# A change to a kernel

A Trainium2 kernel in raw Bass. Each change is traced through the code before it is run; then its result is given, and at the end why.

## The kernel

This version passes the check below. Parts that the changes do not touch are left out, as marked.

~~~python
import numpy as np
import concourse.bass as bass
from concourse import mybir
from contextlib import ExitStack
F32 = mybir.dt.float32
I32 = mybir.dt.int32
I16 = mybir.dt.int16
BF16 = mybir.dt.bfloat16
ALU = mybir.AluOpType
ACT = mybir.ActivationFunctionType
AX = mybir.AxisListType
P = 128
# ... lines 13 to 15 left out
D = 256
KD = D // P
EDGES = 200000
GT = 8
RING = 4
GROUPS = RING * -(-EDGES // (P * GT * RING))
ECOLS = GROUPS * GT
ROUNDS = GROUPS // RING
HEAVY = 6
WIDE = 4
WINDOWS = HEAVY * P // WIDE
PER_BLOCK = P // WIDE
PER_TURN = 4
TURNS = PER_BLOCK // PER_TURN
# ... lines 30 to 34 left out
ROUNDS_MIX = 2
assert all(sum(gs) == RING for _, _, parts, _ in STAGES for _, _, gs in parts)
ROUNDS_HEAVY = sum((b1 - b0) * (sum((j1 - j0) // len(gs) for j0, j1, gs in parts) + 1) for b0, b1, parts, _ in STAGES)
KV_BLOCK = TURNS
RCOLS = TILES * WIDE
UNROLL = 3
SETS = 2
assert RING % SETS == 0
# ... lines 43 to 46 left out
MIXED = -(-TILES // (ROUNDS_MIX * RING - 2))
# ... lines 48 to 63 left out
TOPK = 2
SLOT_TILES = 2 * -(-((ROWS * TOPK + E * (P - 1)) // P) // 2)
# ... lines 66 to 82 left out
class Arena:
    def __init__(self, tensor):
        self.tensor, self.at = tensor, 0
    def take(self, *shape, dtype=F32):
        n = int(np.prod(shape))
        view = self.tensor[:, self.at:self.at + n]
        self.at += n
# ... lines 90 to 128 left out
def graph_layer(nc, x, src, dst, dst_fwd, dst_rev, ew, w_self, w_nb, gnn_bias, w_q, w_kv, w_o, b_out, w_g, b_g, w_1, b_1, w_2, b_2, out):
    ctx = ExitStack()
    with ctx:
        def sb(name, shape, dt=F32):
            return ctx.enter_context(nc.sbuf_tensor(name, shape, dt))
        def ps(name, cols):
            return ctx.enter_context(nc.psum_tensor(name, [P, cols], F32))
        def sem(name):
            return ctx.enter_context(nc.semaphore(name))
# ... lines 138 to 144 left out
        before = sb("before", [P, P])
# ... lines 146 to 158 left out
        wtab = sb("wtab", [1, 2 * (WINDOWS + PER_TURN)], I32)
        zeros = sb("zeros", [P, P], BF16)
        ones_b = sb("ones_b", [P, 2], BF16)
        R_ = sb("R_", [P, PER_TURN * UNROLL * RCOLS])
# ... lines 163 to 179 left out
        at_dst = early.at
# ... lines 181 to 185 left out
        edges = big[:, at_dst + ECOLS:early.at].rearrange("p (a c) -> p a c", a=3)
        cur = early.take(PER_TURN * 3 * UNROLL).rearrange("p (s a c) -> p s a c", s=PER_TURN, a=3)
        S = early.take(SETS * GT, P)
        L = early.take(PER_TURN * UNROLL, P)
        cols = early.take(2, RING * GT)
# ... lines 191 to 193 left out
        idxs = early.take(RING * GT, dtype=I32)
# ... lines 195 to 202 left out
        at_G = early.at
        G = early.take(RING, GT, D)
        at_A = early.at
        A = early.take(TILES, P)
        assert early.at <= big.shape[1] - PAIRS * P, early.at
        dsti = nlo[:, 0:ECOLS].bitcast(I32)
        early.at = at_G
# ... lines 210 to 215 left out
        assert early.at <= at_A
        early.at = at_A
        dfwd = early.take(CHUNKJ * P, dtype=I32)
        drev = early.take(CHUNKJ * P, dtype=I32)
        early.at = at_A
        below, above = (early.take(CHUNKJ * WINDOWS // 2).bitcast(BF16).rearrange("p (j w) -> p j w", j=CHUNKJ)
                        for _ in range(2))
        assert early.at <= at_A + TILES * P
        ends = Arena(sq)
        wrow = ends.take(5, WINDOWS)
        assert ends.at <= 2 * INNER
# ... lines 227 to 232 left out
        assert ends.at <= 2 * INNER
        early.at = KEPT - PART * D
# ... lines 235 to 242 left out
        assert early.at == big.shape[1], early.at
# ... lines 244 to 251 left out
        psBB = ctx.enter_context(nc.psum_tensor("psBB", [P, 2, 512], F32))
        psB = [psBB[:, i, :] for i in range(2)]
        psC = [ps(f"psC{i}", 512) for i in range(2)]
# ... lines 255 to 258 left out
        def wait_apart(eng, *waits):
            for w, v in waits:
                wait(eng, w, v)
            if any(not isinstance(v, int) for _, v in waits):
                eng.sem_inc(passed, 1)
        def within(v, low, high):
            return nc.s_assert_within(v, low, high, skip_runtime_bounds_check_because="it follows from the tables")
# ... lines 266 to 270 left out
        def counts_of(eng, name, words, low, high):
            values = []
            for i, v in enumerate(words):
# ... lines 274 to 276 left out
                values.append(within(eng.snap(held[eng.engine, name, i]), low, high))
            return values
        def groups_of(eng, g, n):
            words = loaded(eng, gtab[0:1, bass.ds(g * 3, 3 * n + 1)])
            first = counts_of(eng, "first", words[0::3], 1, GROUPS * TILES + 1)
            return [(first[j], within(words[3 * j + 1], 0, TILES - 1), within(words[3 * j + 2], 0, P - 1), first[j + 1])
                    for j in range(n)]
        def ends_of(eng, g, n):
            words = counts_of(eng, "first", loaded(eng, gtab[0:1, bass.ds(g * 3, n + 1, 3)]), 1, GROUPS * TILES + 1)
            return [(words[j], words[j + 1]) for j in range(n)]
        def rounds_of(eng, body, end):
            first = 0
            for b0, b1, parts, tiles in STAGES:
                per_block = sum((j1 - j0) // len(gs) for j0, j1, gs in parts) + 1
                with eng.Fori(b0, b1) as b:
                    at = first - b0 * per_block
                    for j0, j1, gs in parts:
                        n = len(gs)
                        with eng.Fori(j0 // n, j1 // n) as k:
                            turns = [(g, k * n + u) if n > 1 else (g, k) for u, g in enumerate(gs)]
                            body(b, turns, b * per_block + k + (at - j0 // n))
                        at += (j1 - j0) // n
                    end(b, b * per_block + at, [b * KV_BLOCK + TURNS + u for u in range(tiles)])
                first += (b1 - b0) * per_block
        def windows_of(eng, W, n=PER_TURN, q0=0):
            words = loaded(eng, wtab[0:1, bass.ds(W * 2, 2 * n + 2 * PER_TURN - 1)])
            turns = WINDOWS * ECOLS
            begin = counts_of(eng, "begin", words[0::2], 1, turns)
            return [((q0 + j) % PER_TURN, begin[j], within(words[2 * j + 1], 0, ECOLS), begin[j + PER_TURN]) for j in range(n)]
# ... lines 306 to 333 left out
        with nc.Block() as block:
# ... lines 335 to 350 left out
            def _(pool):
# ... lines 352 to 365 left out
                nc.gpsimd.iota(wfirst.bitcast(I32).rearrange("p (b j i) -> p b j i", b=HEAVY, j=TURNS),
                               pattern=[[P, HEAVY], [WIDE, TURNS], [WIDE * TURNS, PER_TURN]], base=0,
                               channel_multiplier=0).then_inc(k_more, 1)
                nc.gpsimd.iota(index.bitcast(I32), pattern=[[1, RCOLS]], base=0, channel_multiplier=0).then_inc(k_more, 1)
                nc.gpsimd.memset(zeros[:, :], 0.0).then_inc(k_more, 1)
# ... lines 371 to 420 left out
            def _(dve):
                step = Steps(dve, v1)
                dve.wait_ge(k_done, 9)
                def stats(c):
# ... lines 425 to 429 left out
                    dve.sem_inc(stats1, 1)
                def norms(first, end):
                    for t in range(first, end):
# ... lines 433 to 451 left out
                dve.sem_inc(rng_cols, 1)
# ... lines 453 to 462 left out
                dve.sem_inc(rng_red, 1)
# ... lines 464 to 468 left out
                lo, hi, cnt, total, zero, big_ = (grow[0:1, i, :] for i in range(6))
                step(nc.vector.tensor_copy(lo, psE[0:1, 0:GROUPS]))
                step(nc.vector.tensor_copy(hi, psE[0:1, GROUPS:2 * GROUPS]))
                rmax, rscan, rall = (rrow[0:1, i, :] for i in range(3))
                step(nc.vector.tensor_reduce(rmax, hi.rearrange("p (r s) -> p r s", s=RING), AX.X, ALU.max))
# ... lines 474 to 478 left out
                step(nc.vector.tensor_scalar(rall[:, 1:2], rall[:, 0:1], float(RING), None, ALU.mult))
                step(nc.vector.tensor_scalar(lo, lo, float(HEAVY * P), None, ALU.max))
                step(nc.vector.tensor_scalar(hi, hi, float(HEAVY * P), None, ALU.max))
                dve.sem_inc(lo_ready, 1)
                norms(21, 25)
                stats(4)
                step(nc.vector.tensor_tensor(cnt, hi, lo, ALU.subtract))
# ... lines 486 to 512 left out
                dve.sem_inc(reach, 1)
# ... lines 514 to 516 left out
                low_lanes = psC[1][:, 0:GROUPS].unsqueeze(2).to_broadcast([P, GROUPS, GT])
# ... lines 518 to 533 left out
                dve.sem_inc(reach_excl, 1)
# ... lines 535 to 548 left out
            def _(pe):
# ... lines 550 to 565 left out
                def turns(first, end):
                    for t in range(first, end):
# ... lines 568 to 584 left out
                nc.tensor.matmul(psC[1][:, 0:GROUPS], ones[0:1, :], grow[0:1, 0, :], start=True, stop=True).then_inc(low_row, 1)
# ... lines 586 to 601 left out
        gathered = [sem(f"gathered{s}") for s in range(RING)]
        group_used, cols_ready = sem("group_used"), sem("cols_ready")
        v2, v2k, ps_free = (sem(n) for n in ("v2", "v2k", "ps_free"))
        s_ready, pair_used = [sem(f"s_ready{t}") for t in range(GT)], sem("pair_used")
# ... lines 606 to 609 left out
        abs_ready, cur_ready = ([sem(f"{n}{q}") for q in range(PER_TURN)] for n in ("abs_ready", "cur_ready"))
        next_lanes = sem("next_lanes")
        l_ready, r_ready, lr_used = ([sem(f"{n}{q}") for q in range(PER_TURN)] for n in ("l_ready", "r_ready", "lr_used"))
# ... lines 613 to 619 left out
        mark = [p[:, 2 * RCOLS:2 * RCOLS + 1] for p in (psD, psE)]
        A_quarters = A.rearrange("p h (i l) -> p i h l", i=PER_TURN)
        def odd(v):
            return v - (v >> 1) * 2
        whole = psC[1][:, 0:D]
# ... lines 625 to 629 left out
        mixed = [psC[0], psC[1], psA[0], psA[1], psD, psE]
        late_steps = 0
        with nc.Block() as block:
# ... lines 633 to 665 left out
            def _(pool):
                r0 = pool.value_load(r0tab[0:1, 0:1], min_val=0, max_val=ROUNDS - LIGHT_LEAST)
                HALF = RING * GT // 2
                def take_sources(r, h):
                    nc.gpsimd.tensor_copy(idxs[:, h * HALF:(h + 1) * HALF],
                                          srcs[:, bass.ds(r * (RING * GT) + h * HALF, HALF)]).then_inc(idx_ready, 1)
                def gather_round(i, later):
                    for s in range(RING):
                        if s == 1:
                            if later:
                                wait_apart(pool, (gathered[2], i * (16 * GT)), (gathered[3], i * (16 * GT)))
                            take_sources(within(pool.snap(r0 + i), 0, ROUNDS - 1), 1)
                        if s == 3:
                            wait_apart(pool, (gathered[0], i * (16 * GT) + 16 * GT), (gathered[1], i * (16 * GT) + 16 * GT))
                            take_sources(within(pool.snap(r0 + i + 1), 0, ROUNDS), 0)
                        wait_apart(pool,
                                   (idx_ready, i * 2 + s // 2 + 1),
                                   (group_used, i * RING + s + 1))
# ... lines 684 to 690 left out
                rounds = within(pool.snap(pool.snap(ROUNDS - r0) & MASK), LIGHT_LEAST, ROUNDS)
# ... lines 692 to 694 left out
            def _(act):
                act.wait_ge(tables, 1)
                chunks = act.alloc_register("chunks")
                def select_source(q, pb, f, end):
                    act.reg_mov(chunks, f - pb * UNROLL)
                    with act.Fori(pb, end) as turn:
                        c = within(act.snap(chunks) + turn * UNROLL, 0, ECOLS)
                        act.wait_ge(l_ready[q], act.snap(turn * 2))
# ... lines 703 to 705 left out
                        for t in range(UNROLL - 1):
                            act.wait_ge(lr_used[q], act.snap(turn * UNROLL + t))
                            act.wait_ge(abs_ready[q], act.snap(turn * 2 + t))
                            nc.scalar.activation(L[:, q * UNROLL + t, :], apart[q][:, t, :], ACT.Relu,
                                                 bias=ones[:, 0:1], scale=-1.0).then_inc(l_ready[q], 1)
                def evict(b, p, turn, place):
# ... lines 712 to 714 left out
                    at = within(act.snap(place * WIDE), 0, TURNS * WIDE - WIDE)
                    nc.scalar.activation(A_quarters[:, 2 * p:2 * p + 2, :, bass.ds(at, WIDE)],
# ... lines 717 to 728 left out
                def turn_of(b, j, more):
                    W = b * PER_BLOCK + j * PER_TURN
                    kt = b * KV_BLOCK + j
                    four = windows_of(act, W + 2, PER_TURN if more else 2, 2)
# ... lines 733 to 746 left out
                            turn_of(b, j, True)
                        turn_of(b, TURNS - 1, False)
                        for u in range(tiles):
                            square(b * KV_BLOCK + TURNS + u)
                            root(b * KV_BLOCK + TURNS + u)
            @block.vector
            def _(dve):
                step = Steps(dve, v2)
                for free in (ps_free, kvn_ready, apply_added):
                    dve.sem_inc(free, 1)
                dve.sem_inc(pair_used, SETS)
                for q in range(PER_TURN):
                    dve.sem_inc(abs_ready[q], 1)
                    dve.sem_inc(l_ready[q], 2)
                    dve.sem_inc(r_ready[q], UNROLL)
                    dve.sem_inc(lr_used[q], 2 * UNROLL - 1)
                low = lambda v: v[0:CHUNKP, :]
                shape = [CHUNKP, CHUNKJ, WINDOWS]
                at_window = lambda v: low(v).unsqueeze(1).to_broadcast(shape)
                at_chunk = lambda v: low(v).unsqueeze(2).to_broadcast(shape)
                step(nc.vector.tensor_tensor(below[0:CHUNKP], at_window(wfirst), at_chunk(pmax), ALU.is_gt))
                step(nc.vector.tensor_tensor(above[0:CHUNKP], at_chunk(pmin), at_window(wfirst), ALU.is_ge))
                dve.sem_inc(counts, 1)
                dve.wait_ge(kw_in, 16)
                for k in range(KD):
                    w = per_head(wkv[:, k, :])
                    step(nc.vector.tensor_reduce(wmean[:, k, :], w, AX.X, ALU.add))
                    step(nc.vector.tensor_scalar(wmean[:, k, :], wmean[:, k, :], 1.0 / DH, None, ALU.mult))
                    step(nc.vector.tensor_tensor(w, w, wmean[:, k, :].unsqueeze(2).to_broadcast([P, 2 * HEADS, DH]),
                                                 ALU.subtract))
                step(nc.vector.memset(shift[:, :], 0.0))
                step(nc.vector.tensor_scalar(shift[:, 1::2], wfirst, float(QUAD // WIDE), None, ALU.mult))
                step(nc.vector.memset(S[:, 0:PAIRS, :], 0.0))
                step(nc.vector.memset(psBB[:, :, 0:D], 0.0))
                dve.sem_inc(v2k, 1)
                r0 = dve.value_load(r0tab[0:1, 0:1], min_val=0, max_val=ROUNDS - LIGHT_LEAST)
                dve.wait_ge(counts_row, 1)
                f, c, turns, scan, tmp = (wrow[0:1, i, :] for i in range(5))
                zero = nil[0:1, :]
                step(nc.vector.memset(zero, 0.0))
                step(nc.vector.tensor_copy(f, psD[0:1, 0:WINDOWS]))
                step(nc.vector.scalar_tensor_tensor(out=c, in0=psE[0:1, 0:WINDOWS], scalar=-1.0, in1=f,
                                                    op0=ALU.mult, op1=ALU.subtract))
                step(nc.vector.tensor_scalar(c, c, float(ECOLS), 1.0, ALU.add, ALU.max))
                step(nc.vector.tensor_scalar(c, c, float(UNROLL - 1), 683.0, ALU.add, ALU.mult))
                step(nc.vector.tensor_copy(tmp.bitcast(I32), c))
                step(nc.vector.tensor_scalar(tmp.bitcast(I32), tmp.bitcast(I32), 11, None, ALU.arith_shift_right))
                step(nc.vector.tensor_copy(turns, tmp.bitcast(I32)))
                by_word = wtab[0:1, :].rearrange("p (w c) -> p w c", c=2)
                for q in range(PER_TURN):
                    mine = turns[:, q::PER_TURN]
                    step(nc.vector.tensor_tensor_scan(scan[:, q::PER_TURN], zero[:, q::PER_TURN], mine, 1.0, ALU.add, ALU.add))
                step(nc.vector.memset(wtab[0:1, 0:2 * PER_TURN], 1))
                step(nc.vector.tensor_copy(by_word[:, PER_TURN:, 0], scan))
                step(nc.vector.memset(by_word[:, WINDOWS:, 1], 0))
                step(nc.vector.tensor_copy(by_word[:, 0:WINDOWS, 1], f))
                dve.sem_inc(tables, 1)
                dve.sem_inc(kv_w, 1)
                dve.wait_ge(dots_mm, 1)
                block_due, lane_due, block_before, lane_before, chunks, window, again, pair_due = (dve.alloc_register(n) for n in (
                    "block_due", "lane_due", "block_before", "lane_before", "chunks", "window", "again", "pair_due"))
                for register, value in ((block_due, HEAVY), (lane_due, 0), (block_before, HEAVY), (lane_before, 0)):
                    dve.reg_mov(register, value)
                def add_sum(n):
                    dve.wait_ge(ps_free, n)
                    b = within(dve.snap(block_due), 0, TILES - 1)
                    q = bass.ds(within(dve.snap(lane_due), 0, P - 1), 1)
                    total = psBB[:, within(odd(n), 0, 1), 0:D]
                    nc.vector.scalar_tensor_tensor(out=acc[:, b, :], in0=total, scalar=since[:, q], in1=acc[:, b, :],
                                                   op0=ALU.mult, op1=ALU.add)
                    nc.vector.scalar_tensor_tensor(out=acc[:, b + 1, :], in0=total, scalar=before[:, q], in1=acc[:, b + 1, :],
                                                   op0=ALU.mult, op1=ALU.add).then_inc(ps_free, 1)
                    dve.reg_mov(block_due, dve.snap(block_before))
                    dve.reg_mov(lane_due, dve.snap(lane_before))
                def groups_from(r):
                    g = within(dve.snap(r0 * RING + r * RING), 0, GROUPS - RING)
                    groups = groups_of(dve, g, RING)
                    dve.wait_ge(ps_free, groups[0][0])
                    nc.vector.tensor_copy(cols, dst_wts[:, :, bass.ds(g * GT, RING * GT)]).then_inc(cols_ready, 1)
                    wait_apart(dve, (cols_ready, r + 1))
# ... lines 827 to 834 stand in the diff
                        dve.wait_ge(pair_used, dve.snap(pair_due))
                        add_sum(n)
                        dve.reg_mov(block_before, within(n - first + block, 0, TILES - 1))
                        dve.reg_mov(lane_before, lane)
                        for t in range(GT):
                            c = s * GT + t
                            nc.vector.tensor_scalar(S[:, s % SETS * GT + t, :], index[:, 0:P],
                                                    cols[:, 0, c:c + 1], cols[:, 1, c:c + 1],
                                                    ALU.is_equal, ALU.mult).then_inc(s_ready[t], 1)
                        dve.wait_ge(s_ready[GT - 1], n)
                        nc.vector.tensor_scalar(mine, mine, -float(P), None, ALU.add).then_inc(next_lanes, 1)
                        dve.wait_ge(next_lanes, n)
                def select_place(W, q, pb, f, end):
                    s = q % 2
                    dve.reg_mov(chunks, f - pb * UNROLL)
                    dve.reg_mov(window, W * 2 + 2 * q)
                    with dve.Fori(pb, end) as turn:
                        c = within(dve.snap(chunks) + turn * UNROLL, 0, ECOLS)
                        moved = shift[:, bass.ds(within(dve.snap(window), 0, 2 * WINDOWS - 2), 3)]
                        dve.wait_ge(r_ready[q], dve.snap(turn * UNROLL))
                        nc.vector.tensor_tensor(cur[:, q, :, :], edges[:, :, bass.ds(c, UNROLL)],
                                                moved.unsqueeze(2).to_broadcast([P, 3, UNROLL]), ALU.subtract).then_inc(cur_ready[q], 1)
                        dve.wait_ge(cur_ready[q], turn)
                        for t in range(UNROLL):
                            dve.wait_ge(lr_used[q], dve.snap(turn * UNROLL + t))
                            if t == UNROLL - 1:
                                nc.vector.tensor_scalar(L[:, q * UNROLL + t, :], iota[:, :], cur[:, q, 2, t:t + 1], 0.0,
                                                        ALU.add, ALU.is_equal)
                            nc.vector.tensor_scalar(R[:, q * UNROLL + t, :], index, cur[:, q, 1, t:t + 1],
                                                    cur[:, q, 0, t:t + 1], ALU.is_equal, ALU.mult).then_inc(r_ready[q], 1)
                def head_sums(kt):
                    dve.wait_ge(kv_sq, kt * 2 + 2)
                    nc.vector.tensor_reduce(kvs[:, 0, :], per_head(sq), AX.X, ALU.add).then_inc(v2k, 1)
                def add_bias(b, end, n):
                    mine = acc[:, bass.ds(b * BIASED, n), :]
                    dve.wait_ge(ps_free, end)
                    nc.vector.tensor_tensor(mine, mine, bias[:, :].unsqueeze(1).to_broadcast([P, n, D]),
                                            ALU.add).then_inc(biased, 1)
                    wait_apart(dve, (biased, b + 1))
                def normalise(kt):
                    dve.wait_ge(kv_std, kt + 1)
                    nc.vector.reciprocal(kvs[:, 2, :], kvs[:, 1, :]).then_inc(v2k, 1)
                    wait_apart(dve,
                               (v2k, kt * 2 + 3),
                               (dots_mm, kt + 1))
                    for c in range(2):
                        nc.vector.tensor_tensor(
                            per_head(kvn[:, c * INNER:(c + 1) * INNER]), per_head(psA[c][:, :]),
                            kvs[:, 2, c * HEADS:(c + 1) * HEADS].unsqueeze(2).to_broadcast([P, HEADS, DH]),
                            ALU.mult).then_inc(kvn_ready, 1)
                def body(b, turns, r):
                    groups = iter(groups_from(r))
                    for g, j in turns:
                        kt = b * KV_BLOCK + j
                        W = b * PER_BLOCK + j * PER_TURN
                        select_node(*next(groups))
                        four = windows_of(dve, W)
                        for q in range(PER_TURN):
                            if q and q % (PER_TURN // g) == 0:
                                select_node(*next(groups))
                            if q == 2:
                                head_sums(kt)
                            select_place(W, *four[q])
                        normalise(kt)
                def end_block(b, r, tiles):
                    groups = groups_from(r)
                    select_node(*groups[0])
                    for kt in tiles:
                        head_sums(kt)
                        normalise(kt)
                    select_node(*groups[1])
                    select_node(*groups[2])
                    select_node(*groups[3])
                    add_bias(b, groups[3][4], BIASED + len(tiles))
                    dve.wait_ge(applied, b + 2)
                    nc.vector.tensor_tensor(acc[:, b, :], acc[:, b, :], whole, ALU.add).then_inc(apply_added, 1)
                rounds_of(dve, body, end_block)
                late = Steps(dve, v3)
                def keep_dots():
                    dve.wait_ge(dots_mm, TILES + 1)
                    late(nc.vector.tensor_copy(flat(dots), psC[0][:, :]))
                    late(nc.vector.memset(dots[0:DH, :, DH:P], 0.0))
                    late(nc.vector.memset(dots[DH:P, :, 0:DH], 0.0))
                    dve.sem_inc(masked, 1)
                def keep_dwo():
                    dve.wait_ge(dwo_mm, 1)
                    for i in range(2):
                        late(nc.vector.tensor_copy(flat(dwo[:, 2 * i:2 * i + 2, :]), psA[i][:, :]))
                    dve.sem_inc(dwo_ready, 1)
                def keep_m():
                    dve.wait_ge(m_mm, 1)
                    dve.wait_ge(m_in, 48)
                    for c, got in enumerate((psD, psE)):
                        late(nc.vector.scalar_tensor_tensor(out=mtot[:, c, :], in0=got[:, 0:D], scalar=1.0 / NODES,
                                                            in1=ws[:, c, :], op0=ALU.mult, op1=ALU.add))
                    dve.sem_inc(m_ready, 1)
                def add_mixed(first, end):
                    dve.wait_ge(ps_free, end)
                    for t in range(first, min(first + MIXED, TILES)):
                        dve.wait_ge(x1_mm, t + 1)
                        nc.vector.tensor_tensor(acc[:, t, :], acc[:, t, :], mixed[t % len(mixed)][:, 0:D],
                                                ALU.add).then_inc(x1_add, 1)
                    dve.wait_ge(x1_add, min(first + MIXED, TILES))
                    dve.sem_inc(passed, 1)
                at = 0
                for r in range(ROUNDS_MIX):
                    for s, *group in groups_from(ROUNDS_HEAVY + r):
                        select_node(s, *group)
                        if at == 0:
                            keep_dots()
                        elif at == 1:
                            keep_dwo()
                        elif at == 2:
                            keep_m()
                            add_mixed(0, group[3])
                        else:
                            add_mixed((at - 2) * MIXED, group[3])
                        at += 1
                nonlocal late_steps
                late_steps = late.n
                rounds = within(dve.snap(dve.snap(ROUNDS - r0) & MASK), LIGHT_LEAST, ROUNDS)
                with dve.Fori(ROUNDS_HEAVY + ROUNDS_MIX, rounds) as r:
                    for group in groups_from(r):
                        select_node(*group)
                pairs = dve.value_load(gtab[0:1, 3 * GROUPS:3 * GROUPS + 1], min_val=1, max_val=GROUPS * TILES + 1)
                for n in (pairs, pairs + 1):
                    wait_apart(dve, (pair_used, n))
                    add_sum(n)
                wait_apart(dve, (ps_free, pairs + 2))
                dve.wait_ge(v2, step.n)
            @block.tensor
            def _(pe):
                pe.sem_inc(kv_mm, 1)
# ... lines 968 to 974 stand in the diff
                    for j in range(CHUNKJ):
                        last = nc.tensor.matmul(out_[0:1, 0:WINDOWS], ones_b[0:CHUNKP, 0:1], v[0:CHUNKP, j, :],
                                                start=(j == 0), stop=(j == CHUNKJ - 1))
                last.then_inc(counts_row, 1)
                pe.wait_ge(kv_w, 1)
                blank = S[:, 0:PAIRS, :].rearrange("p t q -> p (t q)")
                nc.tensor.matmul(psC[0][:, :], ident[:, :], blank, start=True, stop=False).then_inc(dots_mm, 1)
                def groups_from(r):
                    g = within(pe.snap(r0 * RING + r * RING), 0, GROUPS - RING)
                    full = pe.snap(r * (16 * GT) + 16 * GT)
                    return [(s, full, *group) for s, group in enumerate(ends_of(pe, g, RING))]
                def sum_group(s, full, first, end):
                    with pe.Fori(first, end) as n:
                        pe.wait_ge(ps_free, pe.snap(n + 1))
                        bank = within(odd(n), 0, 1)
                        pe.wait_ge(gathered[s], full)
                        for t in range(GT):
                            pe.wait_ge(s_ready[t], n)
# ... lines 993 to 998 stand in the diff
                def sum_window(q, pb, f, end):
                    with pe.Fori(pb, end) as turn:
                        for t in range(UNROLL):
                            if t < UNROLL - 1:
                                pe.wait_ge(l_ready[q], pe.snap(turn * 2 + t + 1))
                            pe.wait_ge(r_ready[q], pe.snap(turn * UNROLL + t + 1))
                            nc.tensor.matmul(part[q // 2][:, q % 2, :], L[:, q * UNROLL + t, :], R[:, q * UNROLL + t, :],
                                             start=False, stop=False).then_inc(lr_used[q], 1)
                def close_pair(p):
                    nc.tensor.matmul(mark[p], zeros[:, :], zeros[:, 0:1], start=False, stop=True).then_inc(summed[p], 1)
                def keys_values(kt):
                    wait_apart(pe,
                               (xk_in, kt * 16 + 16),
                               (kvn_ready, kt * 2 + 1))
                    for c in range(2):
                        for k in range(KD):
                            last = nc.tensor.matmul(psA[c][:, :], xk[:, k, :], wkv[:, k, c * INNER:(c + 1) * INNER],
                                                    start=(k == 0), stop=(k == KD - 1))
                    last.then_inc(kv_mm, 1)
                def add_dots(kt, stop=False):
                    pe.wait_ge(kvn_ready, kt * 2 + 3)
                    for h in range(PAIRS):
                        cols = slice(h * P, (h + 1) * P)
                        last = nc.tensor.matmul(psC[0][:, cols], kvn[:, INNER + h * P:INNER + (h + 1) * P],
                                                kvn[:, cols], start=False, stop=stop and h == PAIRS - 1)
                    last.then_inc(dots_mm, 1)
                def apply(b, hi):
                    pe.wait_ge(sup_in[hi % STREAM], b * (16 * (TILES // STREAM)) + 16 * (hi // STREAM) + 16)
                    nc.tensor.matmul(whole, A[:, hi, :], sup_s[hi % STREAM],
                                     start=(hi == 0), stop=(hi == TILES - 1)).then_inc(sup_used, 1)
                def body(b, turns, r):
                    groups = None
                    for g, j in turns:
                        W = b * PER_BLOCK + j * PER_TURN
                        kt = b * KV_BLOCK + j
                        keys_values(kt)
# ... lines 1035 to 1044 stand in the diff
                        add_dots(kt)
                def end_block(b, r, tiles):
                    for kt in tiles:
                        keys_values(kt)
                    groups = groups_from(r)
                    sum_group(*groups[0])
                    wait_apart(pe,
                               (evicted, b * (PER_BLOCK // 2) + PER_BLOCK // 2 + 2),
# ... lines 1053 to 1067 stand in the diff
                    pe.sem_inc(applied, 1)
                rounds_of(pe, body, end_block)
                def dots_out():
                    pe.wait_ge(m_in, 48)
                    pe.wait_ge(masked, 1)
                    for h in range(PAIRS):
                        last = nc.tensor.matmul(psA[h // 2][:, (h % 2) * D:(h % 2 + 1) * D], dots[:, h, :], wo[:, h, :],
                                                start=True, stop=True)
                    last.then_inc(dwo_mm, 1)
                def query_dots_out():
                    pe.wait_ge(dwo_ready, 1)
                    for c, out_ in enumerate((psD, psE)):
# ... lines 1080 to 1087 stand in the diff
                    wait(pe, x1_add, t - len(mixed) + 1)
# ... lines 1089 to 1094 stand in the diff
                    for group in groups_from(ROUNDS_HEAVY + r):
                        sum_group(*group)
                        if at == 0:
                            dots_out()
                        elif at == 1:
# ... lines 1100 to 1111 stand in the diff
        xn2_out = xT_out + sup_out
        stored = [16 * (TILES // DEEP + (s % DEEP == 0)) for s in range(RING3)]
        xn3 = [xn[:, s, :] for s in range(DEEP)] + [R_[:, s * D:(s + 1) * D] for s in range(RING3 - DEEP)]
        ew_in, b2_in, tok_ready, dummy_ready = sem("ew_in"), sem("b2_in"), sem("tok_ready"), sem("dummy_ready")
        places, inv_ready, inv_ph, inv_mm = (sem(n) for n in ("places", "inv_ready", "inv_ph", "inv_mm"))
        inv_L_ready = sem("inv_L_ready")
        route = Arena(accs)
        TE = (TILES, E)
        lg, eq, cand, one1, one2, lg2, both_, ta, tb, exc, slot = (route.take(*TE) for _ in range(11))
        m1, m2, i1, gapv, gexp, den = (route.take(TILES) for _ in range(6))
        te, tc, td, base = (route.take(E) for _ in range(4))
        te_i = route.take(E, dtype=I32)
        trow = route.take(2, SLOT_TILES)
        nt_i = route.take(4, dtype=I32)
        posf = route.take(TILES)
        inv = Arena(accs)
        inv_L = inv.take(2, INV * P)
        inv_R = inv.take(2, INV * 2 * SLOT_TILES)
        inv_H = inv.take(2, INV * SLOT_TILES)
        inv.at = max(inv.at, route.at)
        prob, tok1 = inv.take(TOPK, TILES), inv.take(TOPK, TILES)
        hi, lo = inv.take(TOPK, TILES), inv.take(TOPK, TILES)
        pos_i, hl_i = inv.take(TOPK, TILES, dtype=I32), inv.take(TOPK, TILES, dtype=I32)
        spare = inv.take(2, SLOT_TILES)
        b2 = accs[:, accs.shape[1] - E * D:].rearrange("p (e d) -> p e d", e=E)
        assert inv.at <= accs.shape[1] - E * D, inv.at
        wts_e = big[:, :].rearrange("p (e n) -> p e n", e=E)
        with nc.Block() as block:
            @block.sync
            def _(sp):
                def store(u):
                    sp.wait_ge(xn3_ready, u + 1)
                    sp.dma_start(xn2_d[u * P:(u + 1) * P, :], xn3[u % RING3]).then_inc(xn2_out[u % RING3], 16)
                def store_x1(c):
                    sp.dma_start(rows(out[0:ROWS, :])[:, PART * c:PART * (c + 1), :],
                                 acc[:, PART * c:PART * (c + 1), :]).then_inc(x1_out, 16)
                sp.wait_ge(dummy_ready, 1)
                sp.dma_start(out[ROWS:, :], sup[:, 0, :]).then_inc(x1_out, 16)
                for t in range(TILES):
                    if t % PART == 0:
                        store_x1(t // PART)
                    store(t)
                sp.wait_ge(x1_out, 16 * 8)
                for s in range(RING3):
                    sp.wait_ge(xn2_out[s], stored[s] + 16 * (TILES // RING3 + (s == 0)))
                sp.wait_ge(xn3_ready, TILES)
                sp.dma_start(b2, b_2.partition_broadcast(P)).then_inc(b2_in, 16)
                sp.wait_ge(b2_in, 16)
            @block.gpsimd
            def _(pool):
                def load_expert(e):
                    pool.dma_start(wts_e[:, e, 0:KD * H].rearrange("p (k h) -> p k h", k=KD),
                                   w_1[e, :, :].rearrange("(k p) h -> p k h", p=P)).then_inc(ew_in, 16)
                    pool.dma_start(wts_e[:, e, KD * H:].rearrange("p (j d) -> p j d", j=HJ),
                                   w_2[e, :, :].rearrange("(j p) d -> p j d", p=P)).then_inc(ew_in, 16)
                nc.gpsimd.memset(sup[:, 0, :], 0.0).then_inc(dummy_ready, 1)
                pool.wait_ge(x1_out, 16 * 8)
                pool.wait_ge(xn3_ready, TILES)
                for k in range(TOPK):
                    nc.gpsimd.iota(pos_i[:, k, :], pattern=[[P, TILES]], base=1, channel_multiplier=1).then_inc(tok_ready, 1)
                nc.gpsimd.iota(hl_i[:, 0, 0:1], pattern=[[0, 1]], base=1 + ROWS, channel_multiplier=1).then_inc(tok_ready, 1)
                pool.wait_ge(tok_ready, 3)
                nc.gpsimd.tensor_copy(flat(tok1), flat(pos_i)).then_inc(tok_ready, 1)
                nc.gpsimd.tensor_copy(rown[:, :], hl_i[:, 0, 0:1]).then_inc(tok_ready, 1)
                for e in range(E):
                    load_expert(e)
                pool.wait_ge(ew_in, 16 * 2 * E)
            @block.scalar
            def _(act):
                def root(c):
                    act.wait_ge(stats3, c + 1)
                    part = slice(PART * c, PART * (c + 1))
                    nc.scalar.activation(std[:, part], var[:, part], ACT.Sqrt, bias=epsc[:, :], scale=1.0).then_inc(std3, 1)
                def evacuate(u):
                    act.wait_ge(turned, u + 1)
                    wait(act, gate_mm, u - 1)
                    nc.scalar.activation(flat(xT[:, u % 2, :, :]), psA[u % 2][:, 0:D], ACT.Copy).then_inc(xT3_ready, 1)
                for t in range(PART - 1, TILES + LAG):
                    if t % PART == PART - 1 and t < TILES:
                        root(t // PART)
# ... lines 1192 to 1196 left out
                for i in range(INVS):
# ... lines 1198 to 1200 left out
                    for q in range(INV):
                        at = (2 * q + 1) * SLOT_TILES
                        nc.scalar.activation(inv_R[:, i % 2, at:at + SLOT_TILES],
# ... lines 1204 to 1206 left out
            def _(dve):
# ... lines 1208 to 1221 left out
                for t in range(TILES + LAG):
# ... lines 1223 to 1227 left out
                    if t < TILES:
                        stats(t)
                        if t % PART == PART - 1:
                            dve.wait_ge(v3b, PART * (c + 1))
                            moments(step, slice(PART * c, PART * (c + 1)))
                            dve.sem_inc(stats3, 1)
# ... lines 1234 to 1253 left out
                dve.sem_inc(gap, 1)
                step(nc.vector.tensor_tensor(both_, one1, one2, ALU.add))
                dve.sem_inc(chosen, 1)
# ... lines 1257 to 1261 left out
                step(nc.vector.tensor_copy(flat(ta), psC[1][:, 0:TILES * E]))
# ... lines 1263 to 1267 left out
                step(nc.vector.tensor_tensor(flat(exc), flat(a), psC[1][:, 0:TILES * E], ALU.subtract))
# ... lines 1269 to 1280 left out
                step(nc.vector.tensor_tensor(flat(slot), flat(exc), psC[0][:, 0:TILES * E], ALU.add))
# ... lines 1282 to 1287 left out
                step(nc.vector.tensor_copy(flat(hi), flat(hl_i)))
# ... lines 1289 to 1300 left out
                dve.sem_inc(places, 1)
                for i in range(INVS):
# ... lines 1303 to 1307 left out
                    nc.vector.tensor_tensor(h, iota[:, 0:SLOT_TILES].unsqueeze(1).to_broadcast([P, INV, SLOT_TILES]),
                                            flat(hi)[:, q].unsqueeze(2).to_broadcast([P, INV, SLOT_TILES]),
# ... lines 1310 to 1329 left out
            def _(pe):
# ... lines 1331 to 1349 left out
                nc.tensor.matmul(psC[0][:, 0:TILES * E], before[:, :], flat(both_), start=True, stop=True)
                nc.tensor.matmul(psC[1][:, 0:TILES * E], ones[:, :], flat(both_), start=True, stop=True).then_inc(counted, 1)
# ... lines 1352 to 1369 left out
        assert work.at <= accs.shape[1] - E * D
# ... lines 1371 to 1374 left out
        hidden = (psB, [p[:, :] for p in psC])
# ... lines 1376 to 1387 left out
        with nc.Block() as block:
# ... lines 1389 to 1426 left out
            def _(act):
                act.sem_inc(xsT_ready, 2)
                act.sem_inc(hT_ready, 2 * HJ)
# ... lines 1430 to 1452 left out
            def _(dve):
                dve.sem_inc(y_ready, 2)
# ... lines 1455 to 1477 left out
            def _(pe):
                pe.sem_inc(g1_done, 2)
                pe.sem_inc(g2_done, 2)
# ... lines 1481 to 1486 left out
                def first(c):
# ... lines 1488 to 1505 left out
                def head(c):
                    turn_x(0, 0, 0)
                    turn_x(1, 1, 0)
                    first(c)
                def both(c, b, more):
                    if more:
                        turn_x(c.t + 1, b.s, b.uses + 1)
                    first(c)
# ... lines 1514 to 1552 left out
~~~

## The check

Each version is built for the chip and then run in the instruction-level simulator with its race detector on. The run must end, and the outputs must be finite and agree with the reference within bounds. A version can fail by a data race, a semaphore race, a deadlock, NaN or inf, wrong values, a read of memory that it has not written, or a refusal by the build. The simulator fills memory that was never written with NaN and refuses most reads of bytes that still belong to an earlier tile.

## Change 1, to the kernel above

~~~diff
--- before.py
+++ after.py
@@ -827,8 +827,6 @@
                     return [(s, *group) for s, group in enumerate(groups)]
                 def select_node(s, first, block, lane, end):
                     mine = cols[:, 0, s * GT:(s + 1) * GT]
-                    dve.wait_ge(pair_used, first)
-                    dve.sem_inc(group_used, 1)
                     with dve.Fori(first, end) as n:
                         dve.reg_alu(again, n - first, 1, ALU.min)
                         dve.reg_alu(pair_due, dve.snap(again) + n, 0, ALU.max)
@@ -968,7 +966,7 @@
                 pe.sem_inc(applied, 1)
                 pe.sem_inc(sup_used, STREAM)
                 pe.sem_inc(evicted, 2)
-                pe.sem_inc(group_used, RING - SETS)
+                pe.sem_inc(group_used, RING)
                 r0 = pe.value_load(r0tab[0:1, 0:1], min_val=0, max_val=ROUNDS - LIGHT_LEAST)
                 pe.wait_ge(counts, 1)
                 for out_, v in ((psD, below), (psE, above)):
@@ -993,6 +991,12 @@
                             last = nc.tensor.matmul(psBB[:, bank, 0:D], S[:, s % SETS * GT + t, :],
                                                     G[:, s, t, :], start=(t == 0), stop=(t == GT - 1))
                         last.then_inc(pair_used, 1)
+                def free_group(column):
+                    nc.tensor.matmul(column, zeros[:, :], zeros[:, 0:1], start=False, stop=False).then_inc(group_used, 1)
+                def free_light_group(end):
+                    pe.wait_ge(ps_free, pe.snap(end + 1))
+                    nc.tensor.matmul(psBB[:, within(odd(end), 0, 1), D:D + 1], zeros[:, :], zeros[:, 0:1],
+                                     start=True, stop=True).then_inc(group_used, 1)
                 def open_pair(p, pair):
                     pe.wait_ge(evicted, pe.snap(pair + 1))
                     nc.tensor.matmul(mark[p], zeros[:, :], zeros[:, 0:1], start=True, stop=False)
@@ -1035,10 +1039,13 @@
                         groups = groups or iter(groups_from(r))
                         four = windows_of(pe, W)
                         for q in range(PER_TURN):
-                            if q % (PER_TURN // g) == 0:
+                            summed_now = q % (PER_TURN // g) == 0
+                            if summed_now:
                                 sum_group(*next(groups))
                             if q % 2 == 0:
                                 open_pair(q // 2, b * (PER_BLOCK // 2) + j * (PER_TURN // 2) + q // 2)
+                            if summed_now:
+                                free_group(mark[q // 2])
                             sum_window(*four[q])
                             if q % 2:
                                 close_pair(q // 2)
@@ -1053,15 +1060,20 @@
                                (apply_added, b + 1))
                     for hi in quarters[0]:
                         apply(b, hi)
+                        if hi == 0:
+                            free_group(psC[1][:, D:D + 1])
                     sum_group(*groups[1])
+                    free_group(psC[1][:, D:D + 1])
                     for kt in tiles:
                         add_dots(kt, True)
                     for hi in quarters[1]:
                         apply(b, hi)
                     sum_group(*groups[2])
+                    free_group(psC[1][:, D:D + 1])
                     for hi in quarters[2]:
                         apply(b, hi)
                     sum_group(*groups[3])
+                    free_group(psC[1][:, D:D + 1])
                     for hi in quarters[3]:
                         apply(b, hi)
                     pe.wait_ge(sup_used, b * TILES + TILES + STREAM)
@@ -1080,8 +1092,10 @@
                         for h in range(PAIRS):
                             last = nc.tensor.matmul(out_[:, 0:D], wq[:, h, c * P:(c + 1) * P], dwo[:, h, :],
                                                     start=(h == 0), stop=(h == PAIRS - 1))
+                            if h == 0:
+                                free_group(out_[:, D:D + 1])
                     last.then_inc(m_mm, 1)
-                def mix(t):
+                def mix(t, frees):
                     i = t % PART
                     pe.wait_ge(m_ready, 1)
                     pe.wait_ge(xl_in[i], xl_past + t // PART * 16 + 16)
@@ -1089,6 +1103,8 @@
                     for k in range(KD):
                         last = nc.tensor.matmul(mixed[t % len(mixed)][:, 0:D], xl[:, i, k, :], mtot[:, k, :],
                                                 start=(k == 0), stop=(k == KD - 1))
+                        if frees and k == 0:
+                            free_group(mixed[t % len(mixed)][:, D:D + 1])
                     last.then_inc(x1_mm, 1)
                 at = 0
                 for r in range(ROUNDS_MIX):
@@ -1100,12 +1116,13 @@
                             query_dots_out()
                         else:
                             for t in range((at - 2) * MIXED, min((at - 1) * MIXED, TILES)):
-                                mix(t)
+                                mix(t, t == (at - 2) * MIXED)
                         at += 1
                 rounds = within(pe.snap(pe.snap(ROUNDS - r0) & MASK), LIGHT_LEAST, ROUNDS)
                 with pe.Fori(ROUNDS_HEAVY + ROUNDS_MIX, rounds) as r:
                     for group in groups_from(r):
                         sum_group(*group)
+                        free_light_group(group[3])
         stats3, std3, x1_out = sem("stats3"), sem("std3"), sem("x1_out")
         xn3_ready, turned, xT3_ready, gate_mm = (sem(n) for n in ("xn3_ready", "turned", "xT3_ready", "gate_mm"))
         gap, gap_exp, chosen, counted = (sem(n) for n in ("gap", "gap_exp", "chosen", "counted"))
~~~

### Trace

1. The hunks, in order.
- DVE `select_node`: drops `dve.wait_ge(pair_used, first)` and `dve.sem_inc(group_used, 1)`.
- PE preamble: the credit on `group_used` goes from `RING - SETS` = 2 to `RING` = 4.
- New `free_group(column)`: a zero matmul, start=False, incrementing `group_used`. New `free_light_group(end)`: waits on `ps_free`, then writes column D of a psBB bank with start=True.
- PE `body`: frees on `mark[q // 2]` (psD/psE).
- PE `end_block`: four frees on psC[1] column D.
- `query_dots_out`: a free at h == 0 for each of psD and psE.
- `mix(t, frees)`: a free in the `mixed` bank's column D; the caller passes `t == (at - 2) * MIXED`.
- Light loop: `free_light_group(group[3])` per group.

2. What does the credit mean? The pool waits `(group_used, i * RING + s + 1)`, so the gather of global group m = 4i+s needs m+1. With 4 from the start, m = 0..3 need nothing, m = 4 needs 1 free and m = 7 needs 4. So m needs groups 0..m-4 freed, which are the previous users of the slot of G. Formerly 2 came from PE, and the select of group k waited `pair_used >= first` against a credit of 2, proving groups through k-2 summed. Both forms protect the same slot.

3. Does the removed `pair_used` wait leave the S slots open? In the loop at n = first, `again` = min(0,1) = 0 and `pair_due` = first, so `dve.wait_ge(pair_used, dve.snap(pair_due))` is the same wait. At n = first+1 it is n+1, as before. The copy into `cols` is guarded by `ps_free` and by the DVE's own `s_ready` and `next_lanes` waits, which stay.

4. Does the increment prove that G was read? Each free follows `sum_group`, whose last matmul of the group reads G[:, s, 7, :]. The Trainium skill's TensorE page states that MATMULs start and complete in program order and that only LDWEIGHTS is pulled ahead. A later matmul's completion therefore covers those reads. The increment sits on the matmul itself, not on a sequencer instruction, as the PSUM page requires.

5. `body`, the mark column. With g = 4 the stride is 1. At q=0: sum, `open_pair(0)` (waits `evicted`, start=True on mark[0]), then the free adds 0 to mark[0]. At q=1: sum, free on mark[0], windows, then `close_pair(0)`. At q=2 and 3 the same happens on mark[1]. With g = 2 the frees fall at q=0 and 2, with g = 1 at q=0. Every free lies between opening and closing its pair, so ACT, which evicts after `summed`, is not on that bank. The bit of mark is set by the opening, so zero is added; start=False clears nothing that R's sums use. One free per `next(groups)`, four per round.

6. Could the wait on `evicted` before the free form a cycle? The wait for pair p needs the eviction of pair p-2, already closed in PE order. Printed code on ACT and DVE for those windows waits on `l_ready`, `lr_used`, `cur_ready` and the like, not on `group_used` or `gathered`. The three following groups have their own slots. No cycle.

7. `end_block`, psC[1]. `apply(b, 0)` has start=True and clears the bank's bits; the free after it writes zeros in column 256, the bit being clear, and later frees add zero. `whole` is columns 0..255, untouched. psC[1] is 512 columns, so 256 exists. DVE reads `whole` only after `applied`, which follows the `sup_used` wait, and the last free precedes quarters[3], so no free overlaps that read. The next block's write waits for `apply_added`. Four frees, provided that `quarters[0]` holds 0; its definition is left out, but start=(hi == 0) needs hi = 0 first for the sum to hold.

8. Mix rounds: are 8 groups given 8 frees? At at=0 `dots_out` frees none. At at=1 `query_dots_out` loops over psD and psE with h == 0 once each, so 2 frees cover both. At 2..7 there is one each if the range is not empty. TILES is not printed. KV tiles number HEAVY * KV_BLOCK = 48 plus the extras, and `dots_mm` must reach TILES+1, so TILES is at least 48; the waits on `x1_out` of 16*8 fit seven PART chunks, for example 49. Then MIXED = ceil(49/6) = 9 and the last range is 45..48, not empty. For 48 it is 8 and 40..47. Total 8.

9. Does the late free of at=0 starve anyone? The sum at at=1 needs a group gathered on the free of the group four earlier, the second of the last `end_block`. Groups 2 and 3 likewise have theirs. The gather of group 4 needs the free of group 0, which arrives at at=1 after `dwo_ready`. DVE reaches `keep_dwo` after its select of group 1, which waits on no gather beyond group 0's sum. It resolves.

10. Bits in those banks: `query_dots_out` frees after the h=0 start=True matmul into the same bank, and `mix` after k=0. Column 256 has a clear bit and is overwritten; the sums in 0..255 keep theirs. `last.then_inc(m_mm, 1)` still follows the frees. In `mix`, k=1 follows too, so DVE, waiting on `x1_mm`, never meets the free in the bank.

11. Light groups. Tuple index 3 is `end`. Suppose first=100, end=103: pairs 100, 101, 102 ran, the last in bank 0. The free waits `ps_free >= 104`, issued by `add_sum(103)`, which reads bank 1 (pair 101). That add sits in the next group's select at n=103, needing `pair_used >= 103`; the count is 2+102 = 104. So it runs without pair 103, and PE then writes bank 1. start=True clears bank 1 only, whose sum was consumed; pair 102 in bank 0 is safe. It is the same wait that `sum_group` makes for n=103.

12. Last light group: end should be `pairs`. DVE does `add_sum(pairs)` after `pair_used >= pairs` (it holds pairs+1), giving `ps_free` = pairs+1; the free passes. `add_sum(pairs+1)` reads the opposite bank, so no bank is shared at once.

13. Operands: `zeros` is [P, P] bf16, memset in the first block; rhs is one column, output one fp32 PSUM column on 128 partitions. Legal for TensorE and already used in that form by `open_pair`.

14. A new timing: G slots 2 and 3 can be gathered before DVE's first select. G shares space with tables in left-out lines 210 to 215. Slots 0 and 1 could already be gathered from the block's start, and the printed overlays `below`/`above` lie at `at_A`, beyond G. Whether a table of the hidden lines is read in this block from G's upper half cannot be read here; no printed line shows one.

15. Weighing: counts match in all four phases, no cycle appears, and each new PSUM write lands in a bank that PE owns then. The riskiest new access is the light write to psBB with start=True, closed by `pe.wait_ge(ps_free, pe.snap(end + 1))`. The residual doubt is step 14. The forecast is a pass.

Verdict before the run: it passes the check (chance of passing: 82 in 100).

### Result

The version passed the check. It also gave the right result on a Trainium2 chip.

## Why change 1 passed

A near version deadlocked:

~~~text
DeadlockException: Deadlock detected!
simulate(): machine quiescent with 14 timeline(s) still parked — deadlock:
  Core 0: DVE waits for PE, PE waits for DVE.
  The program has branches, so an instruction said to be still to come may never run.
  Core 0: DVE is stuck at I-12165 (TensorTensor, kernel.py:933): x1_mm (Sem218) is 0 and must be >= 1. PE I-19640 (Matmult, kernel.py:1102) would add 1, but comes 5 instructions after I-24701, where PE is stuck; 48 more instructions would add to it.
  Core 0: PE is stuck at 
~~~

From that version to this one:

~~~diff
--- before.py
+++ after.py
@@ -1093,6 +1093,8 @@
                             last = nc.tensor.matmul(out_[:, 0:D], wq[:, h, c * P:(c + 1) * P], dwo[:, h, :],
                                                     start=(h == 0), stop=(h == PAIRS - 1))
+                            if h == 0:
+                                free_group(out_[:, D:D + 1])
                     last.then_inc(m_mm, 1)
-                def mix(t):
+                def mix(t, frees):
                     i = t % PART
                     pe.wait_ge(m_ready, 1)
@@ -1102,4 +1104,6 @@
                         last = nc.tensor.matmul(mixed[t % len(mixed)][:, 0:D], xl[:, i, k, :], mtot[:, k, :],
                                                 start=(k == 0), stop=(k == KD - 1))
+                        if frees and k == 0:
+                            free_group(mixed[t % len(mixed)][:, D:D + 1])
                     last.then_inc(x1_mm, 1)
                 at = 0
@@ -1107,5 +1111,4 @@
                     for group in groups_from(ROUNDS_HEAVY + r):
                         sum_group(*group)
-                        free_light_group(group[3])
                         if at == 0:
                             dots_out()
@@ -1114,5 +1117,5 @@
                         else:
                             for t in range((at - 2) * MIXED, min((at - 1) * MIXED, TILES)):
-                                mix(t)
+                                mix(t, t == (at - 2) * MIXED)
                         at += 1
                 rounds = within(pe.snap(pe.snap(ROUNDS - r0) & MASK), LIGHT_LEAST, ROUNDS)
~~~

The change could break most easily where the free itself waits on DVE. In the mix rounds the free is tied to a matmul that PE issues anyway: `if frees and k == 0:` in `mix`, and `if h == 0:` in `query_dots_out`. `free_group` adds no wait.

The near version called `free_light_group(group[3])` straight after `sum_group` there. That helper waits `pe.wait_ge(ps_free, pe.snap(end + 1))`, which only `add_sum(end)` satisfies, in the select of the next group. At at=2 DVE first runs `keep_m`, then `add_mixed(0, group[3])`, which waits `x1_mm` >= 1. The matmul that adds it is in `mix`, behind PE's wait. The message shows that: DVE I-12165 at `x1_mm` 0, needing 1 from PE I-19640, after I-24701 where PE is stuck. PE's own wait is cut off in the print, but the message says that PE waits for DVE. With DVE past `keep_m`, so that `m_ready` is given, the one DVE wait still unmet before that matmul is the helper's wait on `ps_free`.

In at=0 and at=1 the same call would pass, since `keep_dots` and `keep_dwo` wait on earlier PE work. The light loop keeps the call safely: DVE does nothing between selects there but the next round's table and `cols` work.

The rule is the code's wait order. That a later matmul covers the earlier reads of G comes from the Trainium skill's TensorE page.

The trace in hindsight. One sentence is false: step 9 says that the select of group 1 waits on no gather beyond group 0's sum. For a group of two or more pairs, the wait at n = first+1 is `pair_used` >= n+1, which needs pair `first` of group 1 itself summed, and so group 1's own gather. Step 9's conclusion stands, because that gather needs only the free of the second group of the last `end_block`. Step 4 decided it, with the counts of steps 2, 5, 7 and 8: four credits, one free per group, each on a later matmul. Steps 11 and 12 recount correctly: `ps_free` 104 for end 103, and `pairs` + 1 at the end.

Step 9 tested the starvation only for at=0 and at=1. It never set a free's wait against `x1_mm` in `add_mixed`, where the near version stopped.

Step 7 rested on the left-out `quarters`, step 8 on the unprinted TILES; the message's one matmul plus 48 more gives 49, its example. Step 14's doubt about left-out lines met no failure in these runs, which is not proof for every schedule.

To carry over. When a release moves from one engine to another, check each call site of a release that waits: what the other engine does between the work and the increment awaited, and whether that needs instructions behind the wait.
